# Moving the store of the masked adjacency chunks in the first layer's loop from the GpSimd queue to the ScalarE queue

A Trainium2 kernel in raw Bass, reviewed for correctness before it was run.

## The reference

~~~python
import numpy as np
import jax
import jax.numpy as jnp
def _softmax(x, axis=-1):
    return jax.nn.softmax(x, axis=axis)
def _gelu(x):
    return jax.nn.gelu(x, approximate=True)
def _silu(x):
    return jax.nn.silu(x)
def _sigmoid(x):
    return jax.nn.sigmoid(x)
def _layernorm(x, axis=-1, eps=1e-05):
    m = jnp.mean(x, axis=axis, keepdims=True)
    v = jnp.var(x, axis=axis, keepdims=True)
    return (x - m) / jnp.sqrt(v + eps)
def _scatter_add(tgt, idx, src, axis=0):
    return tgt.at[idx].add(src)
def _segment_sum(src, seg, n):
    return jax.ops.segment_sum(src, seg, n)
kernel_name = 'mk_adj_seq_d2_adj_r2_e6bbbb'
def setup_inputs(seed: int=0):
    np.random.seed(seed)
    _w = jnp.asarray
    def _rec_inputs():
        import jax
        import jax.numpy as jnp
        _gk = jax.random.key(seed)
        x = -0.0005207 + 1.001 * jax.random.normal(jax.random.fold_in(_gk, 1), (128, 64, 128), jnp.float32)
        _a = jax.random.bernoulli(jax.random.fold_in(_gk, 2), 0.0625, (128, 64, 64))
        _a = jnp.logical_or(_a, jnp.swapaxes(_a, -1, -2))
        _a = jnp.logical_or(_a, jnp.eye(64, dtype=bool))
        _af = _a.astype(jnp.float32)
        _af = _af * jax.random.uniform(jax.random.fold_in(_gk, 3), (128, 64, 64), jnp.float32, 0.05, 0.000488281)
        adj = _af
        return (x, adj)
    x, adj = _rec_inputs()
    def _L0_gnn_setup():
        import jax, jax.numpy as jnp
        import numpy as np
        EPS = 0.001
        key = jax.random.key(seed)
        k1, k2, k3, k4 = jax.random.split(key, 4)
        B, N, F = (8, 1024, 128)
        x = jax.random.normal(k1, (B, N, F), dtype=jnp.float32)
        a = jax.random.uniform(k2, (B, N, N), dtype=jnp.float32) / N
        W = jax.random.normal(k3, (F, F), dtype=jnp.float32) * (1.0 / np.sqrt(F))
        b = jnp.zeros((F,), dtype=jnp.float32)
        gamma = jnp.ones((F,), dtype=jnp.float32)
        beta = jnp.zeros((F,), dtype=jnp.float32)
        return {'x': x, 'a': a, 'W': W, 'b': b, 'gamma': gamma, 'beta': beta}
    _L0_gnn_all = _L0_gnn_setup()
    _L0_gnn_in = {k: v for k, v in _L0_gnn_all.items() if k in ('W', 'b', 'gamma', 'beta')}
    del _L0_gnn_all
    def _L1_gnn_setup():
        import jax, jax.numpy as jnp
        import numpy as np
        B, N, D, H = (32, 64, 128, 128)
        LN_EPS = 1e-05
        def _mlp(x, W1, b1, g, beta, W2, b2):
            h = x @ W1 + b1
            mu = jnp.mean(h, axis=-1, keepdims=True)
            var = jnp.var(h, axis=-1, keepdims=True)
            h = (h - mu) * jax.lax.rsqrt(var + LN_EPS) * g + beta
            h = jax.nn.gelu(h, approximate=False)
            return h @ W2 + b2
        key = jax.random.key(seed)
        ks = jax.random.split(key, 10)
        s = lambda fan_in: 1.0 / np.sqrt(fan_in)
        return {'slots': jax.random.normal(ks[0], (B, N, D), dtype=jnp.float32), 'adjacency': jax.random.uniform(ks[1], (B, N, N), dtype=jnp.float32), 'We1': jax.random.uniform(ks[2], (2 * D, H), minval=-s(2 * D), maxval=s(2 * D), dtype=jnp.float32), 'be1': jnp.zeros((H,), jnp.float32), 'ge': jnp.ones((H,), jnp.float32), 'bge': jnp.zeros((H,), jnp.float32), 'We2': jax.random.uniform(ks[3], (H, D), minval=-s(H), maxval=s(H), dtype=jnp.float32), 'be2': jnp.zeros((D,), jnp.float32), 'Wn1': jax.random.uniform(ks[4], (2 * D, H), minval=-s(2 * D), maxval=s(2 * D), dtype=jnp.float32), 'bn1': jnp.zeros((H,), jnp.float32), 'gn': jnp.ones((H,), jnp.float32), 'bgn': jnp.zeros((H,), jnp.float32), 'Wn2': jax.random.uniform(ks[5], (H, D), minval=-s(H), maxval=s(H), dtype=jnp.float32), 'bn2': jnp.zeros((D,), jnp.float32)}
    _L1_gnn_all = _L1_gnn_setup()
    _L1_gnn_in = {k: v for k, v in _L1_gnn_all.items() if k in ('We1', 'be1', 'ge', 'bge', 'We2', 'be2', 'Wn1', 'bn1', 'gn', 'bgn', 'Wn2', 'bn2')}
    del _L1_gnn_all
    return {'x': x, 'adj': adj, 'L0_gnn_W': _L0_gnn_in['W'], 'L0_gnn_b': _L0_gnn_in['b'], 'L0_gnn_gamma': _L0_gnn_in['gamma'], 'L0_gnn_beta': _L0_gnn_in['beta'], 'L1_gnn_We1': _L1_gnn_in['We1'], 'L1_gnn_be1': _L1_gnn_in['be1'], 'L1_gnn_ge': _L1_gnn_in['ge'], 'L1_gnn_bge': _L1_gnn_in['bge'], 'L1_gnn_We2': _L1_gnn_in['We2'], 'L1_gnn_be2': _L1_gnn_in['be2'], 'L1_gnn_Wn1': _L1_gnn_in['Wn1'], 'L1_gnn_bn1': _L1_gnn_in['bn1'], 'L1_gnn_gn': _L1_gnn_in['gn'], 'L1_gnn_bgn': _L1_gnn_in['bgn'], 'L1_gnn_Wn2': _L1_gnn_in['Wn2'], 'L1_gnn_bn2': _L1_gnn_in['bn2']}
def reference(x, adj, L0_gnn_W, L0_gnn_b, L0_gnn_gamma, L0_gnn_beta, L1_gnn_We1, L1_gnn_be1, L1_gnn_ge, L1_gnn_bge, L1_gnn_We2, L1_gnn_be2, L1_gnn_Wn1, L1_gnn_bn1, L1_gnn_gn, L1_gnn_bgn, L1_gnn_Wn2, L1_gnn_bn2):
    import jax
    import jax.numpy as jnp
    def _L0_gnn_ref(x, a, W, b, gamma, beta):
        import jax, jax.numpy as jnp
        import numpy as np
        EPS = 0.001
        h = jnp.einsum('bnm,bmf->bnf', a, x @ W) + b
        mu = jnp.mean(h, axis=1, keepdims=True)
        var = jnp.var(h, axis=1, keepdims=True)
        hn = (h - mu) * jax.lax.rsqrt(var + EPS) * gamma + beta
        s = hn * jax.nn.sigmoid(hn)
        return s + x
    def _L1_gnn_ref(slots, adjacency, We1, be1, ge, bge, We2, be2, Wn1, bn1, gn, bgn, Wn2, bn2):
        import jax, jax.numpy as jnp
        import numpy as np
        B, N, D, H = (32, 64, 128, 128)
        LN_EPS = 1e-05
        def _mlp(x, W1, b1, g, beta, W2, b2):
            h = x @ W1 + b1
            mu = jnp.mean(h, axis=-1, keepdims=True)
            var = jnp.var(h, axis=-1, keepdims=True)
            h = (h - mu) * jax.lax.rsqrt(var + LN_EPS) * g + beta
            h = jax.nn.gelu(h, approximate=False)
            return h @ W2 + b2
        b, n, d = slots.shape
        ei = jnp.broadcast_to(slots[:, :, None, :], (b, n, n, d))
        ej = jnp.broadcast_to(slots[:, None, :, :], (b, n, n, d))
        edge_feat = jnp.concatenate([ei, ej], axis=-1)
        edge_out = _mlp(edge_feat, We1, be1, ge, bge, We2, be2)
        mask = 1.0 - jnp.eye(n, dtype=slots.dtype)
        w = adjacency * mask
        messages = jnp.einsum('bij,bijd->bid', w, edge_out)
        node_input = jnp.concatenate([slots, messages], axis=-1)
        delta = _mlp(node_input, Wn1, bn1, gn, bgn, Wn2, bn2)
        return slots + delta
    x = _L0_gnn_ref(x, adj, L0_gnn_W, L0_gnn_b, L0_gnn_gamma, L0_gnn_beta)
    x = _L1_gnn_ref(x, adj, L1_gnn_We1, L1_gnn_be1, L1_gnn_ge, L1_gnn_bge, L1_gnn_We2, L1_gnn_be2, L1_gnn_Wn1, L1_gnn_bn1, L1_gnn_gn, L1_gnn_bgn, L1_gnn_Wn2, L1_gnn_bn2)
    return x
_drawn_inputs = setup_inputs
def setup_inputs(seed=0):
    import zlib
    import numpy as np
    out = dict(_drawn_inputs(seed))
    spreads = {'L0_gnn_b': (0.0, 0.8),
     'L0_gnn_gamma': (1.0, 0.2),
     'L0_gnn_beta': (0.0, 0.1),
     'L1_gnn_be1': (0.0, 0.8),
     'L1_gnn_ge': (1.0, 0.6),
     'L1_gnn_bge': (0.0, 0.8),
     'L1_gnn_be2': (0.0, 0.713),
     'L1_gnn_bn1': (0.0, 0.1),
     'L1_gnn_gn': (1.0, 0.2),
     'L1_gnn_bgn': (0.0, 0.27),
     'L1_gnn_bn2': (0.0, 0.1)}
    factors = {}
    for name, (base, spread) in spreads.items():
        noise = np.random.default_rng([zlib.crc32(name.encode()), seed]).standard_normal(out[name].shape)
        drawn = base * np.exp(spread * noise) if base else spread * noise
        out[name] = jnp.asarray(drawn.astype(out[name].dtype))
    for name, factor in factors.items():
        out[name] = (out[name] * factor).astype(out[name].dtype)
    return out
~~~

## The kernel before

This version passed the check below.

Parts that the change does not touch are left out, as marked.

~~~python
from contextlib import ExitStack
import numpy as np
import concourse.bass as bass
from concourse import mybir
F32 = mybir.dt.float32
F32R = mybir.dt.float32r
ACT = mybir.ActivationFunctionType
ALU = mybir.AluOpType
AX = mybir.AxisListType
P = 128
NB = 128
N = 64
D = 128
GB = 4
NG = NB // GB
JH = 2
JW = N // JH
Q = P // JW
T = N // Q
GE = JH * GB * T
CH = 512
NC = NB * N // CH
PAIRS = CH // P
EPS0, EPS1 = 1e-3, 1e-5
C_ID, C_OFF, C_OFFE, C_CEN, C_NB, C_BM, C_ROW, C_SEL = 0, 128, 256, 384, 512, 1024, 1032, 1034
C_ALL = C_SEL + T * P
TB = 4
AW = N // TB
R_B, R_A, R_S, R_C = 0, 2 * JW, 2 * JW + 2 * AW, 2 * JW + 2 * AW + 4 * GB
R_END = R_C + 2
CT = 2
CW = CT * GB * D
CK = JH * T // CT
LAG = 4
RING = 8
OPERAND = {c: (c,) for c in range(GB)}
TURN = 7
# ... lines 38 to 74 left out
def build(nc, x, adj, consts, w, out):
    with ExitStack() as ctx:
        def sb(name, shape, dt=F32):
            return ctx.enter_context(nc.sbuf_tensor(name, shape, dt))
        def sem(name):
            return ctx.enter_context(nc.semaphore(name))
        psum = ctx.enter_context(nc.psum_tensor("psum", [P, 8 * 512], F32))
        bank = [psum[:, 512 * i:512 * i + 512] for i in range(8)]
        x1T = sb("x1T", [P, NB * N])
        hT = sb("hT", [P, NB * N])
        wE = sb("wE", [P, NG * GE])
        rE = sb("rE", [P, NG * GE])
        cst = sb("cst", [P, C_SEL])
        wt = {n: sb(n, [P, D]) for n in ("W", "Wa", "Wb", "We2", "Wna", "Wnb", "Wn2", "Wag", "Wbg")}
        ge_b = sb("ge_b", [P, D])
        bge_b = sb("bge_b", [P, D])
        be2_b = sb("be2_b", [P, D])
        cols = sb("cols", [P, 16])
        B0, GAM, BET, BE1, BN1, GN, BGN, BE1C, BN1C, EPSC, BN2, MEAN4 = 0, 1, 2, 3, 4, 5, 6, 7, 8, 9, 11, 12
        ones = sb("ones", [P, D])
        bn1_b = sb("bn1_b", [P, D])
        ident = cst[:, C_ID:C_ID + P]
        pick = [sb(f"pick{i}", [P, T * P], F32R) for i in range(JH)]
        nodes = [sb(f"nodes{i}", [P, TB * GB * D], F32R) for i in range(JH)]
        big = sb("big", [P, RING * CW])
        wblk = sb("wblk", [P, JH * GB * T * 32])
        Xf = sb("Xf", [P, GB * D])
        X2 = [sb(f"X2_{i}", [P, 2 * GB * D], F32R) for i in range(2)]
        Xhi = [x2[:, 0:GB * D] for x2 in X2]
        Xlo = [x2[:, GB * D:2 * GB * D] for x2 in X2]
        x1s = sb("x1s", [P, GB * N])
        gs = sb("gs", [P, 2 * D])
        adM_d = nc.dram_tensor("adM_d", [NC, P, CH], F32, kind="Internal").ap()
        s_d = nc.dram_tensor("s_d", [NG, JH, 2, GB * T, P], F32, kind="Internal").ap()
        x_d = nc.dram_tensor("x_d", [NG, 2 * P, GB * D], F32, kind="Internal").ap()
        w_in, c_in, w_ready, w_psum, w_cols, w_row, w_done = map(sem, ("w_in", "c_in", "w_ready", "w_psum", "w_cols", "w_row", "w_done"))
        col_of = {"L0_gnn_b": B0, "L0_gnn_gamma": GAM, "L0_gnn_beta": BET, "L1_gnn_be1": BE1,
                  "L1_gnn_bn1": BN1, "L1_gnn_gn": GN, "L1_gnn_bgn": BGN, "L1_gnn_bn2": BN2}
        turned = big[:, 2048:2048 + 2 * D]
        with nc.Block() as block:
            @block.sync
            def _(sp):
                n = 0
                for dst, src in ([(cst[:], consts[:, 0:C_SEL]), (big[:, 0:T * P], consts[:, C_SEL:C_ALL]),
                                  (wt["W"][:], w["L0_gnn_W"]), (wt["Wa"][:], w["L1_gnn_We1"][0:D, :]),
                                  (wt["Wb"][:], w["L1_gnn_We1"][D:2 * D, :]), (wt["We2"][:], w["L1_gnn_We2"]),
                                  (wt["Wna"][:], w["L1_gnn_Wn1"][0:D, :]), (wt["Wnb"][:], w["L1_gnn_Wn1"][D:2 * D, :]),
                                  (wt["Wn2"][:], w["L1_gnn_Wn2"]),
                                  (ge_b[:], w["L1_gnn_ge"].partition_broadcast(P)),
                                  (bge_b[:], w["L1_gnn_bge"].partition_broadcast(P)),
                                  (be2_b[:], w["L1_gnn_be2"].partition_broadcast(P))]):
                    sp.dma_start(dst, src).then_inc(w_in, 16)
                    n += 16
                assert n == 16 * 12
            @block.gpsimd
            def _(pool):
                for name, c in col_of.items():
                    pool.dma_start(cols[:, c:c + 1], w[name].unsqueeze(1)).then_inc(c_in, 16)
            @block.tensor
            def _(pe):
                pe.wait_ge(w_in, 192)
                pe.wait_ge(c_in, 128)
                pe.matmul(bank[0][:, 0:2], cst[:, C_CEN:C_CEN + P], cols[:, BE1:BE1 + 2], start=True, stop=True).then_inc(w_psum, 1)
                pe.wait_ge(w_cols, 1)
                pe.matmul(bank[1][:, 0:D], cols[:, BE1C:BE1C + 1].broadcast_to([P, P]), ident, start=True, stop=True).then_inc(w_psum, 1)
                pe.matmul(bank[4][:, 0:D], cols[:, BN1C:BN1C + 1].broadcast_to([P, P]), ident, start=True, stop=True)
                pe.transpose(bank[2][:, 0:D], wt["We2"][:], ident)
                pe.transpose(bank[2][:, D:2 * D], be2_b[:], ident).then_inc(w_psum, 1)
                pe.wait_ge(w_cols, 2)
                pe.matmul(bank[3][:, 0:D], turned[:, 0:D], wt["Wnb"][:], start=True, stop=True, skip_group_check=True)
                pe.matmul(bank[3][:, D:2 * D], turned[:, D:2 * D], wt["Wnb"][:], start=False, stop=True,
                          skip_group_check=True).then_inc(w_psum, 1)
            @block.scalar
            def _(act):
                act.wait_ge(w_in, 192)
                for jh in range(JH):
                    act.copy(pick[jh][0:R_END, :], big[0:R_END, 0:T * P]).then_inc(w_done, 1)
                act.wait_ge(w_row, 6 + 2 * GB)
                act.copy(nodes[1][R_S:R_END, :].rearrange("p (b n) -> p b n", b=TB),
                         big[R_S:R_END, 5400:5400 + GB * D].unsqueeze(1).broadcast_to([R_END - R_S, TB, GB * D]))
            @block.vector
            def _(v):
                v.memset(ones[:], 1.0)
                v.memset(wblk[:], 0.0)
                v.memset(cols[:, EPSC:EPSC + 1], EPS0)
                v.memset(cols[:, EPSC + 1:EPSC + 2], EPS1).then_inc(w_ready, 1)
                v.wait_ge(w_in, 192)
                r = 1
                for i, name in enumerate(("Wa", "Wb", "Wna", "Wnb")):
                    m = cols[:, MEAN4 + i:MEAN4 + i + 1]
                    v.tensor_reduce(m, wt[name][:], AX.X, ALU.add).then_inc(w_ready, 1)
                    v.wait_ge(w_ready, r + 1)
                    v.tensor_scalar(m, m, 1.0 / D, None, ALU.mult).then_inc(w_ready, 1)
                    v.wait_ge(w_ready, r + 2)
                    v.tensor_scalar(wt[name][:], wt[name][:], m, None, ALU.subtract).then_inc(w_ready, 1)
                    r += 3
                v.wait_ge(w_ready, r)
                v.tensor_tensor(wt["Wag"][:], wt["Wa"][:], ge_b[:], ALU.mult)
                v.tensor_tensor(wt["Wbg"][:], wt["Wb"][:], ge_b[:], ALU.mult)
                v.wait_ge(w_psum, 1)
                v.tensor_copy(cols[:, BE1C:BE1C + 2], bank[0][:, 0:2]).then_inc(w_cols, 1)
                v.wait_ge(w_psum, 2)
                v.wait_ge(w_psum, 3)
                v.tensor_copy(turned, bank[2][:, 0:2 * D]).then_inc(w_cols, 1)
                rows = slice(R_S, R_END)
                be1_g, row_b = big[rows, 4800:4800 + D], big[rows, 4600:4600 + D]
                v.tensor_tensor(be1_g, bank[1][rows, 0:D], ge_b[rows, :], ALU.mult).then_inc(w_row, 1)
                v.wait_ge(w_psum, 4)
                v.tensor_copy(bn1_b[:], bank[4][:, 0:D])
                v.tensor_copy(wt["We2"][:], bank[3][:, 0:D])
                v.tensor_copy(be2_b[:], bank[3][:, D:2 * D])
                v.wait_ge(w_row, 1)
                v.tensor_scalar(be1_g, be1_g, cst[rows, C_ROW + 1:C_ROW + 2], None, ALU.mult).then_inc(w_row, 1)
                v.wait_ge(w_row, 2)
                v.scalar_tensor_tensor(out=row_b, in0=bge_b[rows, :], scalar=cst[rows, C_ROW:C_ROW + 1], in1=be1_g,
                                       op0=ALU.mult, op1=ALU.add).then_inc(w_row, 1)
                v.wait_ge(w_row, 3)
                hi, lo, hi_g = big[rows, 5000:5000 + D], big[rows, 5200:5200 + D], big[rows, 5400:5400 + GB * D]
                v.tensor_copy(nodes[0][rows, 0:D], row_b).then_inc(w_row, 1)
                v.wait_ge(w_row, 4)
                v.tensor_copy(hi, nodes[0][rows, 0:D].bitcast(F32)).then_inc(w_row, 1)
                v.wait_ge(w_row, 5)
                v.tensor_tensor(lo, row_b, hi, ALU.subtract).then_inc(w_row, 1)
                for g in range(GB):
                    v.tensor_scalar(hi_g[:, D * g:D * g + D], hi, cst[rows, C_BM + g:C_BM + g + 1], None, ALU.mult).then_inc(w_row, 1)
                v.wait_ge(w_row, 6 + GB)
                for g in range(GB):
                    v.scalar_tensor_tensor(out=hi_g[:, D * g:D * g + D], in0=lo, scalar=cst[rows, C_BM + 4 + g:C_BM + 5 + g],
                                           in1=hi_g[:, D * g:D * g + D], op0=ALU.mult, op1=ALU.add).then_inc(w_row, 1)
                v.wait_ge(w_row, 6 + 2 * GB)
                v.tensor_copy(nodes[0][rows, :].rearrange("p (b n) -> p b n", b=TB),
                              hi_g.unsqueeze(1).broadcast_to([R_END - R_S, TB, GB * D]))
        xin = [hT[:, CH * k:CH * k + CH] for k in range(NC)]
        adin = [big[:, 512 * i:512 + 512 * i] for i in range(4)]
        lin = [rE[:, 256 * k:256 + 256 * k] for k in range(NC)]
        adT = [big[:, 2560 + 512 * i:3072 + 512 * i] for i in range(2)]
        adM = [big[:, 3584 + 512 * i:4096 + 512 * i] for i in range(2)]
        yT = [big[:, 4608 + 512 * i:5120 + 512 * i] for i in range(2)]
        bn = wblk[:, 0:NB * 6]
        sc = Xf
        in0 = [sem(f"in0_{i}") for i in range(2)]
        z0, t_done, xT_done, adT_done, y_done, yT_done, h_done, hT_done, bn_done, adM_out = map(
            sem, ("z0", "t_done", "xT_done", "adT_done", "y_done", "yT_done", "h_done", "hT_done", "bn_done", "adM_out"))
        x_rows = x.rearrange("b n d -> (b n) d")
        t_banks = [(bank[0], bank[1], bank[2]), (bank[5], bank[6], bank[7])]
        with nc.Block() as block:
            @block.sync
            def _(sp):
                sp.wait_ge(z0, 1)
                for k2 in range(NC // 2):
                    p = k2 % 2
                    if k2 >= 2:
                        sp.wait_ge(t_done, 2 * k2 - 2)
                    sp.dma_start(hT[:, 2 * CH * k2:2 * CH * k2 + 2 * CH].rearrange("p (c d) -> p c d", d=D),
                                 x_rows[2 * CH * k2:2 * CH * k2 + 2 * CH, :].rearrange("(c p) d -> p c d", p=P)).then_inc(in0[p], 16)
                    for b2 in range(2):
                        sp.dma_start(big[N * b2:N * b2 + N, 2 * CH * p:2 * CH * p + 2 * CH]
                                     .rearrange("p (c b j) -> p c b j", b=2, j=N)[:, :, b2, :],
                                     adj[16 * k2:16 * k2 + 16].rearrange("(c b) i j -> b i c j", b=2)[b2]).then_inc(in0[p], 16)
                    for k in (2 * k2, 2 * k2 + 1):
                        for jh in range(JH):
                            sp.dma_start(lin[k][:, P * jh:P * jh + P].rearrange("p (q j) -> p q j", q=Q),
                                         adj[8 * k:8 * k + 8].rearrange("g (t q) (h j) -> h (g t) q j", q=Q, h=JH)[jh]).then_inc(in0[p], 16)
            @block.tensor
            def _(pe):
                def turn(k):
                    p = k % 4
                    x_bank, ad_bank, lin_bank = t_banks[k % 2]
                    pe.wait_ge(in0[k // 2 % 2], 112 * (k // 4 + 1))
                    if k >= 2:
                        pe.wait_ge(xT_done, k - 1)
                        pe.wait_ge(adT_done, k - 1)
                    for c in range(4):
                        pe.transpose(x_bank[:, 128 * c:128 * c + 128], xin[k][:, 128 * c:128 * c + 128], ident)
                        pe.transpose(ad_bank[:, 128 * c:128 * c + 128], adin[p][:, 128 * c:128 * c + 128], ident)
                    for jh in range(JH):
                        last = pe.transpose(lin_bank[:, P * jh:P * jh + P], lin[k][:, P * jh:P * jh + P], ident)
                    last.then_inc(t_done, 1)
                def neighbours(k):
                    p = k % 2
                    pe.wait_ge(adT_done, k + 1)
                    if k >= 1:
                        pe.wait_ge(yT_done, k)
                    for c in range(4):
                        last = pe.matmul(bank[3][:, 128 * c:128 * c + 128], xin[k][:, 128 * c:128 * c + 128],
                                         adT[p][:, 128 * c:128 * c + 128], start=True, stop=True)
                    last.then_inc(y_done, 1)
                def product(k):
                    pe.wait_ge(yT_done, k + 1)
                    if k >= 1:
                        pe.wait_ge(hT_done, k)
                    pe.matmul(bank[4][:], wt["W"][:], yT[k % 2], start=True, stop=True).then_inc(h_done, 1)
                for k in range(NC + 2):
                    if k < NC:
                        turn(k)
                    if 1 <= k <= NC:
                        neighbours(k - 1)
                    if k >= 2:
                        product(k - 2)
            @block.scalar
            def _(act):
                for k in range(NC + 2):
                    if k < NC:
                        act.wait_ge(t_done, k + 1)
                        act.copy(x1T[:, CH * k:CH * k + CH], t_banks[k % 2][0][:]).then_inc(xT_done, 1)
                    if 1 <= k <= NC:
                        act.wait_ge(y_done, k)
                        if k >= 3:
                            act.wait_ge(h_done, k - 2)
                        act.copy(yT[(k - 1) % 2], bank[3][:]).then_inc(yT_done, 1)
                    if k >= 2:
                        act.wait_ge(h_done, k - 1)
                        act.activation(hT[:, CH * (k - 2):CH * (k - 1)], bank[4][:], ACT.Identity,
                                       bias=cols[:, B0:B0 + 1]).then_inc(hT_done, 1)
            @block.vector
            def _(v):
                for k in range(NC + 2):
                    p = k % 2
                    if k < NC:
                        v.wait_ge(t_done, k + 1)
                        if k >= 2:
                            v.wait_ge(y_done, k - 1)
                            v.wait_ge(adM_out, 16 * (k - 1))
                        _, ad_bank, lin_bank = t_banks[p]
                        v.tensor_copy(adT[p], ad_bank[:])
                        v.tensor_tensor(adM[p].rearrange("p (c n) -> p c n", n=P), ad_bank[:].rearrange("p (c n) -> p c n", n=P),
                                        cst[:, C_OFF:C_OFF + P].unsqueeze(1).broadcast_to([P, PAIRS, P]), ALU.mult)
                        v.tensor_tensor(wE[:, 256 * k:256 * k + 256].rearrange("p (c h r) -> p c h r", c=2, h=JH),
                                        lin_bank[:, 0:256].rearrange("p (h c r) -> p c h r", c=2, h=JH),
                                        cst[:, C_OFFE:C_OFFE + P].rearrange("p (h r) -> p h r", h=JH)
                                        .unsqueeze(1).broadcast_to([P, 2, JH, GB * T]), ALU.mult).then_inc(adT_done, 1)
                    if k >= 2:
                        v.wait_ge(hT_done, k - 1)
                        for b in range(8 * (k - 2), 8 * (k - 1)):
                            last = v.bn_stats(bn[:, 6 * b:6 * b + 6], hT[:, N * b:N * b + N])
                        last.then_inc(bn_done, 1)
            @block.gpsimd
            def _(pool):
                pool.memset(big[:, 0:4 * CH], 0.0).then_inc(z0, 1)
                for k in range(NC):
                    pool.wait_ge(adT_done, k + 1)
                    if k >= 1:
                        pool.wait_ge(adM_out, 16 * k)
                    pool.dma_start(adM_d[k], adM[k % 2]).then_inc(adM_out, 16)
                pool.wait_ge(adM_out, 16 * NC)
        a_dve, a_var, a_sd = map(sem, ("a_dve", "a_var", "a_sd"))
        with nc.Block() as block:
            @block.vector
            def _(v):
                n = 0
                def then(ins):
                    nonlocal n
                    n += 1
                    ins.then_inc(a_dve, 1)
                    v.wait_ge(a_dve, n)
                st = bn.rearrange("p (b s) -> p b s", s=6)
                me, ve, mo, vo = (st[:, :, i] for i in (1, 2, 4, 5))
                mean, var, tmp = big[:, 0:128], big[:, 128:256], big[:, 256:384]
                scale, shift = sc[:, 0:128], sc[:, 128:256]
                then(v.tensor_tensor(mean, me, mo, ALU.add))
                then(v.tensor_tensor(tmp, me, mo, ALU.subtract))
                then(v.tensor_tensor(tmp, tmp, tmp, ALU.mult))
                then(v.tensor_tensor(var, ve, vo, ALU.add))
                then(v.tensor_scalar(var, var, 1.0 / N, None, ALU.mult))
                then(v.tensor_scalar(mean, mean, 0.5, None, ALU.mult))
                v.scalar_tensor_tensor(out=var, in0=tmp, scalar=0.25, in1=var, op0=ALU.mult, op1=ALU.add).then_inc(a_var, 1)
                v.wait_ge(a_sd, 1)
                then(v.reciprocal(scale, tmp))
                then(v.tensor_scalar(scale, scale, cols[:, GAM:GAM + 1], None, ALU.mult))
                then(v.tensor_tensor(tmp, mean, scale, ALU.mult))
                v.tensor_scalar(shift, tmp, -1.0, cols[:, BET:BET + 1], ALU.mult, ALU.add)
            @block.scalar
            def _(act):
                act.wait_ge(a_var, 1)
                act.activation(big[:, 256:384], big[:, 128:256], ACT.Sqrt, bias=cols[:, EPSC:EPSC + 1]).then_inc(a_sd, 1)
        AT = [big[:, 0 + 512 * i:512 + 512 * i] for i in range(2)]
        BT = [big[:, 1024 + 512 * i:1536 + 512 * i] for i in range(2)]
        A2 = [big[:, 2048 + 512 * i:2560 + 512 * i] for i in range(2)]
        B2 = [big[:, 3072 + 512 * i:3584 + 512 * i] for i in range(2)]
        nbs = [big[:, 4096 + 4 * i:4100 + 4 * i] for i in range(2)]
        b2s = [big[:, 4112 + 16 * i:4128 + 16 * i] for i in range(2)]
        sE = hT[:, 0:NG * GE]
        ab_psum, ab_done, nb_psum, nb_done, gram_done, add_done, var_done, sq_done, st_psum, st_hi, st_done = map(
            sem, ("ab_psum", "ab_done", "nb_psum", "nb_done", "gram_done", "add_done", "var_done", "sq_done",
                  "st_psum", "st_hi", "st_done"))
        s_out = [sem(f"s_out{i}") for i in range(2)]
        hm_done, hn_done, silu_done, x1_done = map(sem, ("hm_done", "hn_done", "silu_done", "x1_done"))
        def store_s(sp, k):
            sp.wait_ge(st_done, 2 * k + 2)
            for part, src in enumerate((Xhi[k % 2], Xlo[k % 2])):
                for jh in range(JH):
                    sp.dma_start(s_d[4 * k:4 * k + 4, jh, part].rearrange("c r e -> r c e"),
                                 src[GB * T * jh:GB * T * (jh + 1), :].bitcast(F32).rearrange("p (c e) -> p c e", e=P)
                                 ).then_inc(s_out[k % 2], 16)
        half = lambda k: slice(256 * (k % 2), 256 * (k % 2) + 256)
        with nc.Block() as block:
            @block.gpsimd
            def _(pool):
                pool.memset(wblk[:], 0.0)
            @block.tensor
            def _(pe):
                def ab(k):
                    pe.wait_ge(x1_done, k + 1)
                    if k >= 2:
                        pe.wait_ge(ab_done, 4 * k - 4)
                    a_bank, b_bank = bank[4 * (k % 2)], bank[4 * (k % 2) + 1]
                    pe.matmul(a_bank[:], wt["Wa"][:], x1T[:, CH * k:CH * k + CH], start=True, stop=True)
                    pe.matmul(b_bank[:], wt["Wb"][:], x1T[:, CH * k:CH * k + CH], start=True, stop=True).then_inc(ab_psum, 1)
                def gram(k):
                    p = k % 2
                    pe.wait_ge(ab_done, 4 * k + 4)
                    if k >= 2:
                        pe.wait_ge(var_done, k - 1)
                    for gg in range(2):
                        if gg == 1:
                            if k >= 1:
                                pe.wait_ge(add_done, 2 * k - 1)
                            for c in range(PAIRS):
                                last = pe.matmul(bank[6][:, c:c + 1], B2[p][:, P * c:P * c + P], ones[:, 0:1],
                                                 start=(c == 0), stop=True, skip_group_check=True)
                            last.then_inc(nb_psum, 1)
                        o = bank[2 + p][:, 128 * gg:128 * gg + 128]
                        view = lambda m: m[:, 256 * gg:256 * gg + 256].rearrange("p (g t q) -> p q g t", g=GB, q=Q)
                        for q in range(Q):
                            pe.matmul(o[JW * q:JW * q + JW, :], ones[:, 0:JW],
                                      view(A2[p])[:, q].unsqueeze(1).broadcast_to([P, JH, GB, T]),
                                      start=(gg == 0), stop=False, skip_group_check=True)
                        for jh in range(JH):
                            for g in range(GB):
                                for q in range(Q):
                                    c0 = (jh * GB + g) * T
                                    b0 = 256 * gg + N * g + JW * jh
                                    pe.matmul(o[JW * q:JW * q + JW, c0:c0 + T], BT[p][:, b0:b0 + JW],
                                              view(AT[p])[:, q, g], start=False, stop=True, skip_group_check=True)
                    pe.wait_ge(nb_done, k + 1)
                    for b in range(2):
                        for jh in range(JH):
                            o = bank[6][:, 64:80].rearrange("p (c h d b) -> p h b c d", h=JH, d=2, b=2)[:, jh, b]
                            m = C_NB + (b * JH + jh) * P
                            last = pe.matmul(o, cst[:, m:m + P], nbs[p].rearrange("p (c d) -> p c d", d=2),
                                             start=(b + jh == 0), stop=True, skip_group_check=True)
                    last.then_inc(gram_done, 1)
                def turn(k):
                    pe.wait_ge(sq_done, k + 1)
                    if k >= 1:
                        pe.wait_ge(st_done, k)
                    for c in range(2):
                        last = pe.transpose(bank[7][:, 256 * (k % 2) + P * c:256 * (k % 2) + P * c + P],
                                            sE[:, 256 * k + P * c:256 * k + P * c + P], ident)
                    last.then_inc(st_psum, 1)
                for k in range(NC + 3):
                    if k < NC:
                        ab(k)
                    if 1 <= k <= NC:
                        gram(k - 1)
                    if k >= 3:
                        turn(k - 3)
            @block.scalar
            def _(act):
                def silu(k):
                    h = hT[:, CH * k:CH * k + CH]
                    act.wait_ge(hn_done, k + 1)
                    act.activation(h, h, ACT.Silu).then_inc(silu_done, 1)
                silu(0)
                silu(1)
                for k in range(NC + 4):
                    if k < NC:
                        p = k % 2
                        a_bank, b_bank = bank[4 * p], bank[4 * p + 1]
                        act.wait_ge(ab_psum, k + 1)
                        if k >= 2:
                            act.wait_ge(gram_done, k - 1)
                        act.mul(AT[p], a_bank[:], 2.0).then_inc(ab_done, 1)
                        act.activation(A2[p], a_bank[:], ACT.Square).then_inc(ab_done, 1)
                        act.activation(BT[p], b_bank[:], ACT.Identity, bias=cols[:, BE1C:BE1C + 1]).then_inc(ab_done, 1)
                        act.activation(B2[p], b_bank[:], ACT.Square, bias=cols[:, BE1C:BE1C + 1]).then_inc(ab_done, 1)
                    if 2 <= k <= NC + 1:
                        act.wait_ge(var_done, k - 1)
                        act.activation(sE[:, 256 * (k - 2):256 * (k - 1)], rE[:, 256 * (k - 2):256 * (k - 1)], ACT.Sqrt,
                                       bias=cols[:, EPSC + 1:EPSC + 2]).then_inc(sq_done, 1)
                    if k >= 4:
                        batch = (k - 4) // 2
                        act.wait_ge(st_psum, k - 3)
                        if batch >= 2:
                            act.wait_ge(s_out[batch % 2], 64 * (batch // 2))
                        act.copy(Xhi[batch % 2][:, half(k - 4)], bank[7][:, half(k - 4)]).then_inc(st_hi, 1)
                    if k + 2 < NC:
                        silu(k + 2)
            @block.vector
            def _(v):
                def normalise(k):
                    h = hT[:, CH * k:CH * k + CH].rearrange("p (b n) -> p b n", n=N)
                    nb = CH // N
                    scale, shift = (sc[:, 128 * i + nb * k:128 * i + nb * k + nb].unsqueeze(2).broadcast_to([P, nb, N]) for i in range(2))
                    v.tensor_tensor(h, h, scale, ALU.mult).then_inc(hm_done, 1)
                    v.wait_ge(hm_done, k + 1)
                    v.tensor_tensor(h, h, shift, ALU.add).then_inc(hn_done, 1)
                def add_x(k):
                    c = slice(CH * k, CH * k + CH)
                    v.wait_ge(silu_done, k + 1)
                    v.tensor_tensor(x1T[:, c], x1T[:, c], hT[:, c], ALU.add).then_inc(x1_done, 1)
                for k in range(3):
                    normalise(k)
                add_x(0)
                add_x(1)
                for k in range(NC + 3):
                    if k < NC:
                        c = slice(256 * k, 256 * k + 256)
                        v.wait_ge(nb_psum, k + 1)
                        v.tensor_copy(nbs[k % 2], bank[6][:, 0:PAIRS]).then_inc(nb_done, 1)
                    if k + 2 < NC:
                        add_x(k + 2)
                    if k + 3 < NC:
                        normalise(k + 3)
                    if k >= 3:
                        batch = (k - 3) // 2
                        v.wait_ge(st_hi, k - 2)
                        v.tensor_tensor(Xlo[batch % 2][:, half(k - 3)], bank[7][:, half(k - 3)],
                                        Xhi[batch % 2][:, half(k - 3)].bitcast(F32), ALU.subtract).then_inc(st_done, 1)
                    if k < NC:
                        v.wait_ge(gram_done, k + 1)
                        b2 = bank[6][:, 64:80]
                        v.tensor_copy(b2s[k % 2], b2).then_inc(add_done, 1)
                        v.wait_ge(add_done, 2 * k + 1)
                        v.tensor_tensor(rE[:, c].rearrange("p (c t) -> p c t", t=T),
                                        bank[2 + k % 2][:, 0:256].rearrange("p (c t) -> p c t", t=T),
                                        b2s[k % 2].unsqueeze(2).broadcast_to([P, 2 * JH * GB, T]), ALU.add).then_inc(add_done, 1)
                        v.wait_ge(add_done, 2 * k + 2)
                        v.tensor_scalar(rE[:, c], rE[:, c], 1.0 / D, 0.0, ALU.mult, ALU.max).then_inc(var_done, 1)
                    if 1 <= k <= NC:
                        v.wait_ge(sq_done, k)
                        v.reciprocal(rE[:, 256 * (k - 1):256 * k], sE[:, 256 * (k - 1):256 * k])
            @block.sync
            def _(sp):
                for k in range(NC // 2 - 1):
                    store_s(sp, k)
        gsT = hT
        z = [big[:, CW * i:CW * i + CW] for i in range(RING)]
        hbuf = [psum[:, CW * i:CW * i + CW] for i in range(2)]
        psS, psX, psT = bank[4:6], bank[6], bank[7]
        op_in = [sem(f"op_in{i}") for i in range(JH)]
        x_out = sem("x_out")
        (x1s_ready, x_psum, xf_ready, x_lo, w_blk, h_ready, z_ready, g_ready, sum_done, gs_ready,
         gsT_psum, gsT_ready) = map(sem, ("x1s_ready", "x_psum", "xf_ready", "x_lo", "w_blk", "h_ready", "z_ready",
                                          "g_ready", "sum_done", "gs_ready", "gsT_psum", "gsT_ready"))
        def chunk(c):
            return c // (CK // JH), CT * (c % (CK // JH))
        with nc.Block() as block:
# ... lines 523 to 554 left out
            LOADS = 4 * 16
            @block.gpsimd
            def _(pool):
                def operand(g):
                    pool.wait_ge(x_psum, g)
                    pool.tensor_copy(x1s[:], x1T[:, bass.ds(g * (GB * N), GB * N)]).then_inc(x1s_ready, 1)
                    pool.wait_ge(x1s_ready, g + 1)
                def split(g, par):
                    pool.wait_ge(xf_ready, g + 1)
                    pool.tensor_tensor(Xlo[par], Xf[:], Xhi[par].bitcast(F32), ALU.subtract).then_inc(x_lo, 1)
                    pool.wait_ge(x_lo, g + 1)
                def weights(g, jh):
                    if not (isinstance(g, int) and g < 1):
                        pool.wait_ge(sum_done, g * CK + (CK // JH * (jh + 1) - CK))
                    half = GB * T * 32
                    for q in range(Q):
                        src = wE[JW * q:JW * q + JW, bass.ds(g * GE + GB * T * jh, GB * T)].rearrange("p (g h t) -> p g h t", g=GB, h=2)
                        whole = wblk[JW * q:JW * q + JW, half * jh:half * jh + half]
                        dst = bass.AP(whole.tensor, whole.offset + 8 * q,
                                      [list(whole.ap[0]), [T * 32, GB], [8 * 32, 2], [33, 8]])
                        pool.tensor_copy(dst, src).then_inc(w_blk, 1)
                        pool.wait_ge(w_blk, g * (2 * Q) + (Q * jh + q + 1))
                def group(g, par, last=False):
                    weights(g, 0)
# ... lines 579 to 584 left out
                group(0, 0)
                with pool.Fori(0, NG // 2 - 1) as i:
                    group(i * 2 + 1, 1)
                    group(i * 2 + 2, 0)
# ... lines 589 to 721 left out
        with nc.Block() as block:
            @block.sync
            def _(sp):
                for k in range(NC):
                    if k >= 4:
                        sp.wait_ge(n_psum, k - 3)
                    sp.dma_start(adm[k % 4], adM_d[k]).then_inc(ad_in[k % 4], 16)
            @block.tensor
            def _(pe):
# ... lines 731 to 844 left out
NAMES = ["L0_gnn_W", "L0_gnn_b", "L0_gnn_gamma", "L0_gnn_beta", "L1_gnn_We1", "L1_gnn_be1", "L1_gnn_ge", "L1_gnn_bge",
         "L1_gnn_We2", "L1_gnn_be2", "L1_gnn_Wn1", "L1_gnn_bn1", "L1_gnn_gn", "L1_gnn_bgn", "L1_gnn_Wn2", "L1_gnn_bn2"]
def kernel(**inputs):
# ... lines 848 to 852 left out
    ap = {n: nc.dram_tensor(n, a.shape, mybir.dt.from_np(a.dtype), kind="ExternalInput").ap() for n, a in arrays.items()}
    out = nc.dram_tensor("out", (NB, N, D), F32, kind="ExternalOutput").ap()
# ... lines 855 to 858 left out
~~~

## The change

The masked, transposed adjacency chunks `adM` are spilled to `adM_d` for the last phase. The change issues these 16 stores from ScalarE's hardware descriptor queue, inside the loop that already follows VectorE's progress, and leaves GpSimd only the initial memset. Each store is started as soon as `adT_done` shows its chunk is written, so it overlaps the copies and matmuls of the same trip. One wait after the loop still holds the block until all stores have landed.

~~~diff
--- before.py
+++ after.py
@@ -277,16 +277,19 @@
                     if k < NC:
                         act.wait_ge(t_done, k + 1)
                         act.copy(x1T[:, CH * k:CH * k + CH], t_banks[k % 2][0][:]).then_inc(xT_done, 1)
                     if 1 <= k <= NC:
+                        act.wait_ge(adT_done, k)
+                        act.dma_start(adM_d[k - 1], adM[(k - 1) % 2]).then_inc(adM_out, 16)
                         act.wait_ge(y_done, k)
                         if k >= 3:
                             act.wait_ge(h_done, k - 2)
                         act.copy(yT[(k - 1) % 2], bank[3][:]).then_inc(yT_done, 1)
                     if k >= 2:
                         act.wait_ge(h_done, k - 1)
                         act.activation(hT[:, CH * (k - 2):CH * (k - 1)], bank[4][:], ACT.Identity,
                                        bias=cols[:, B0:B0 + 1]).then_inc(hT_done, 1)
+                act.wait_ge(adM_out, 16 * NC)
             @block.vector
             def _(v):
                 for k in range(NC + 2):
                     p = k % 2
@@ -310,14 +313,8 @@
                         last.then_inc(bn_done, 1)
             @block.gpsimd
             def _(pool):
                 pool.memset(big[:, 0:4 * CH], 0.0).then_inc(z0, 1)
-                for k in range(NC):
-                    pool.wait_ge(adT_done, k + 1)
-                    if k >= 1:
-                        pool.wait_ge(adM_out, 16 * k)
-                    pool.dma_start(adM_d[k], adM[k % 2]).then_inc(adM_out, 16)
-                pool.wait_ge(adM_out, 16 * NC)
         a_dve, a_var, a_sd = map(sem, ("a_dve", "a_var", "a_sd"))
         with nc.Block() as block:
             @block.vector
             def _(v):
~~~

## The check

The check is the build for the chip, then a run in the instruction-level simulator with its race detector on. The run must end, and the outputs must be finite and agree with the reference within bounds. The ways it can end:

A. it passes
B. a data race: two accesses to the same memory (SBUF, PSUM or DRAM) that nothing orders, a PSUM bank conflict among them
C. a semaphore race: a wait that different increments can meet, or an increment or clear that is not ordered with a wait and can change what the wait sees
D. deadlock or hang: instructions wait on each other for ever, whether the build finds the cycle, the simulator stops, or the run times out
E. NaN or inf turns up in an output or on the way
F. wrong values: finite, but they differ from the reference by more than the check allows
G. a read of memory that was never written or still holds another tile's data, or an access out of bounds
H. the build refuses the kernel: no space, an operand or instruction that the hardware rules do not allow, or a check of the builder such as low-precision accumulation
I. the chip stops the program with an error

## The review, before the run

The sizes are `NC = 128*64/512 = 16` chunks. `adM` has two buffers of [128, 512] fp32, and one semaphore, `adM_out`, counts all 16 stores.

**Producer to store.** VectorE writes `adM[p]`, and a later instruction of the same trip increments `adT_done`. ScalarE waits `act.wait_ge(adT_done, k)` before it stores chunk k-1. This is the same guard GpSimd used (`adT_done, k + 1` for chunk k). Safe.

**Store to buffer reuse.** At trip k VectorE overwrites `adM[k % 2]`, last read by store k-2. Its only guard is `v.wait_ge(adM_out, 16 * (k - 1))`. That count means "stores 0..k-2 have landed" only if store k-1 cannot have contributed before they landed.

The old GpSimd loop made this true. It ran `pool.wait_ge(adM_out, 16 * k)` before issuing store k, so one store at a time was in flight on the semaphore. The new ScalarE code has no such wait.

The first trips:
- At ScalarE trip 1, after `adT_done >= 1`, store 0 of `adM[0]` is issued.
- ScalarE then waits for `y_done >= 1`. At trip 2 it waits for `t_done >= 3` and `adT_done >= 2`, and issues store 1 of `adM[1]`. None of these waits depends on store 0 landing: VectorE's trip 1 has no `adM_out` wait, because of `if k >= 2`.
- VectorE's trip 2 waits for `adM_out >= 16` and then rewrites `adM[0]`.

By then both stores can be in flight. The value 16 can come from store 0 alone, from store 1 alone, or from a mixture such as 10 + 6.

In general, issuing store k-1 needs `adT_done >= k`. That carries VectorE's trip k-1 wait of `16*(k-2)`, which covers store k-3 at most. Store k-2 is never ordered before store k-1, so the ambiguity holds for k = 2..15.

Sharing the ScalarE queue does not rescue it. The Trainium skill's page "DMA: Bandwidth & Descriptors" says a DMA's 16 increments come from engines that finish independently. It also says completion is not FIFO per issuing engine, and that two DMAs in flight on one semaphore can satisfy a wait early. A 128-partition store uses all 16 engines, so a fast engine can add store 1's increment before a slow one adds store 0's.

The consequence would be VectorE writing `adM[0]` while store 0 still reads it. The underlying hazard is therefore also a data race, but the ambiguous wait comes first. Actual timing may hide it, since a 256 KiB store may finish within a trip, but an ordering-based detector does not depend on that.

**Other DMA semaphores.** `in0` is split by parity, and its refill waits on `t_done`, after the earlier count of 112 was consumed. `s_out` is also split by parity and waited for in full batches. `w_in` is waited for only at its total. `adM_out` is now the one semaphore waited on partway with two transfers outstanding.

**Final wait.** `act.wait_ge(adM_out, 16 * NC)` asks for 256, the sum of 16 stores. It can be met only by all of them, so the later reads of `adM_d` are safe.

**Deadlock.** ScalarE's new wait for `adT_done >= k` precedes `y_done >= k`, which already needs `adT_done >= k` through `neighbours(k-1)`. VectorE's trip k-1 needs only stores through k-3, issued by ScalarE trip k-2. No cycle.

**GpSimd.** It keeps the memset and `z0`.

**Build rules, shapes, numerics.** A plain SBUF-to-DRAM fp32 store from ScalarE uses the hardware path, with no cast. Source and destination are both [128, 512]. PSUM use and arithmetic are unchanged.

The least trusted place is VectorE's `adM_out` wait, together with the unserialised `act.dma_start(adM_d[k - 1], ...)`.

Chances: A 0.12, B 0.12, C 0.72, D 0.01, E 0.005, F 0.01, G 0.005, H 0.005, I 0.005.

Forecast: C

## The result

The version failed with a semaphore race.

~~~text
SemaphoreRace: DVE (I-743) waits for semaphore $118 adM_out >= 16, which can be met by Activation (I-592) (incremented it to 16) and also by Activation (I-598) (incremented it to 32): on hardware the wait may pass after either.
~~~

## The repair

A later version passed the same check. Against the failing version:

~~~diff
--- before.py
+++ after.py
@@ -207,20 +207,21 @@
         xin = [hT[:, CH * k:CH * k + CH] for k in range(NC)]
         adin = [big[:, 512 * i:512 + 512 * i] for i in range(4)]
         lin = [rE[:, 256 * k:256 + 256 * k] for k in range(NC)]
         adT = [big[:, 2560 + 512 * i:3072 + 512 * i] for i in range(2)]
         adM = [big[:, 3584 + 512 * i:4096 + 512 * i] for i in range(2)]
         yT = [big[:, 4608 + 512 * i:5120 + 512 * i] for i in range(2)]
         bn = wblk[:, 0:NB * 6]
         sc = Xf
         in0 = [sem(f"in0_{i}") for i in range(2)]
-        z0, t_done, xT_done, adT_done, y_done, yT_done, h_done, hT_done, bn_done, adM_out = map(
-            sem, ("z0", "t_done", "xT_done", "adT_done", "y_done", "yT_done", "h_done", "hT_done", "bn_done", "adM_out"))
+        z0, t_done, xT_done, adT_done, y_done, yT_done, h_done, hT_done, bn_done = map(
+            sem, ("z0", "t_done", "xT_done", "adT_done", "y_done", "yT_done", "h_done", "hT_done", "bn_done"))
+        adM_out = [sem(f"adM_out{i}") for i in range(2)]
         x_rows = x.rearrange("b n d -> (b n) d")
         t_banks = [(bank[0], bank[1], bank[2]), (bank[5], bank[6], bank[7])]
         with nc.Block() as block:
             @block.sync
             def _(sp):
                 sp.wait_ge(z0, 1)
                 for k2 in range(NC // 2):
                     p = k2 % 2
                     if k2 >= 2:
@@ -273,37 +274,38 @@
                         product(k - 2)
             @block.scalar
             def _(act):
                 for k in range(NC + 2):
                     if k < NC:
                         act.wait_ge(t_done, k + 1)
                         act.copy(x1T[:, CH * k:CH * k + CH], t_banks[k % 2][0][:]).then_inc(xT_done, 1)
                     if 1 <= k <= NC:
                         act.wait_ge(adT_done, k)
-                        act.dma_start(adM_d[k - 1], adM[(k - 1) % 2]).then_inc(adM_out, 16)
+                        act.dma_start(adM_d[k - 1], adM[(k - 1) % 2]).then_inc(adM_out[(k - 1) % 2], 16)
                         act.wait_ge(y_done, k)
                         if k >= 3:
                             act.wait_ge(h_done, k - 2)
                         act.copy(yT[(k - 1) % 2], bank[3][:]).then_inc(yT_done, 1)
                     if k >= 2:
                         act.wait_ge(h_done, k - 1)
                         act.activation(hT[:, CH * (k - 2):CH * (k - 1)], bank[4][:], ACT.Identity,
                                        bias=cols[:, B0:B0 + 1]).then_inc(hT_done, 1)
-                act.wait_ge(adM_out, 16 * NC)
+                for p in range(2):
+                    act.wait_ge(adM_out[p], 16 * (NC // 2))
             @block.vector
             def _(v):
                 for k in range(NC + 2):
                     p = k % 2
                     if k < NC:
                         v.wait_ge(t_done, k + 1)
                         if k >= 2:
                             v.wait_ge(y_done, k - 1)
-                            v.wait_ge(adM_out, 16 * (k - 1))
+                            v.wait_ge(adM_out[p], 16 * (k // 2))
                         _, ad_bank, lin_bank = t_banks[p]
                         v.tensor_copy(adT[p], ad_bank[:])
                         v.tensor_tensor(adM[p].rearrange("p (c n) -> p c n", n=P), ad_bank[:].rearrange("p (c n) -> p c n", n=P),
                                         cst[:, C_OFF:C_OFF + P].unsqueeze(1).broadcast_to([P, PAIRS, P]), ALU.mult)
                         v.tensor_tensor(wE[:, 256 * k:256 * k + 256].rearrange("p (c h r) -> p c h r", c=2, h=JH),
                                         lin_bank[:, 0:256].rearrange("p (h c r) -> p c h r", c=2, h=JH),
                                         cst[:, C_OFFE:C_OFFE + P].rearrange("p (h r) -> p h r", h=JH)
                                         .unsqueeze(1).broadcast_to([P, 2, JH, GB * T]), ALU.mult).then_inc(adT_done, 1)
                     if k >= 2:
~~~

## Why

**The lines at fault.** ScalarE now issues each store with `act.dma_start(adM_d[k - 1], adM[(k - 1) % 2]).then_inc(adM_out, 16)`. All 16 stores add to the one semaphore `adM_out`. VectorE guards the reuse of `adM[k % 2]` with `v.wait_ge(adM_out, 16 * (k - 1))`, which is meant to say that stores 0 to k-2 have landed. It says so only if store k-1 cannot add anything before those have landed.

The removed GpSimd loop gave that guarantee. It ran `pool.wait_ge(adM_out, 16 * k)` before issuing store k, so only one store was in flight at a time. The change moved the store but did not carry this wait across.

**How the message arises.**
1. The threshold in the message is 16. Since 16 * (k - 1) = 16 only for k = 2, the waiter is VectorE's trip 2, about to rewrite `adM[0]`. It needs store 0.
2. ScalarE issues store 0 in its trip 1, after `adT_done >= 1`.
3. ScalarE issues store 1 in its trip 2, after `adT_done >= 2`. VectorE reaches that value at the end of its trip 1, which has no `adM_out` wait because of `if k >= 2`.
4. Nothing between the two stores waits for store 0 to land. Increments of store 1 can therefore stand in for missing increments of store 0, and a count of 16 no longer shows that store 0 has landed.

The message names two Activation increments, to 16 and to 32, six instruction numbers apart. From the store of trip 1 to the store of trip 2 there are also six steps, if each wait counts as one instruction: the `y_done` wait, the `yT` copy, the `t_done` wait, the `x1T` copy, the `adT_done` wait and the store. So I-592 and I-598 fit stores 0 and 1.

**The repair.** `adM_out` becomes two semaphores. Three lines do the work:
- the list `adM_out = [sem(f"adM_out{i}") for i in range(2)]`;
- the increment on `adM_out[(k - 1) % 2]`;
- the wait `v.wait_ge(adM_out[p], 16 * (k // 2))`.

At trip k the earlier stores of that parity number k // 2: one at k = 2 and k = 3, two at k = 4. The next store of the same parity is store k. It needs `adT_done >= k + 1`, which VectorE signals only after this wait. Each semaphore therefore has at most one store in flight, and the count can be met in only one way.

This is a cure, since the wait now proves that the right buffer has been read out. It also lets two stores overlap, which the GpSimd loop did not allow.

The trimmed `map(sem, ...)` tuple and the closing loop `act.wait_ge(adM_out[p], 16 * (NC // 2))` only follow from the split. The single closing wait for 16 * 16 = 256 was already unambiguous, because it needs every store.

**Not settled.** The tool named only the wait for 16. By the same argument the waits of trips 3 to 15 were ambiguous too, but no message shows it. Whether any value would have come out wrong is not shown. Keeping one semaphore and having ScalarE wait for the previous store before issuing the next should also remove the ambiguity, at the cost of stalling ScalarE (not run).

## On a chip

Yes, it could do harm. The Trainium skill's page "DMA: Bandwidth & Descriptors" says that a DMA's 16 increments come from engines that finish independently, and that two DMAs in flight on one semaphore can satisfy a wait early; VectorE could then overwrite `adM[0]` while store 0 still reads it, leaving wrong rows in `adM_d`. How often the timing would expose this is not shown, and nothing was run on a chip.

## The review in hindsight

The review was right in both cause and letter. One detail went too far: 16 from store 1 alone is not to be expected on a chip, since both stores use the same 16 engines and an engine's increment lands only after that engine's earlier writes; the mixture is the real case, and it is enough. The deciding step was to ask what `16 * (k - 1)` on a shared counter assumes, then to notice that `pool.wait_ge(adM_out, 16 * k)` had made it true and had no counterpart in the ScalarE loop. Tracing the first trips gave the exact pair of stores: trip 1 of VectorE has no `adM_out` wait, so store 1 can be issued before store 0 has landed, and trip 2's wait for 16 is the first ambiguous one. That is the threshold in the tool's message.

It also closed the tempting excuse that both stores share the ScalarE queue, and it separated the safe closing wait for 256 from the unsafe partial waits. It mentioned the data race underneath as a consequence, but no run shows whether the checker would have reported that as well.

## What to carry to other kernels

When a DMA is moved from one engine's stream to another, list every wait the old stream ran before issuing it; a wait that looks like mere pacing may be what gives a shared count its meaning. For every partial wait on a DMA semaphore, ask whether a later DMA on the same semaphore can be issued before the one waited for has landed. If it can, give each buffer slot its own semaphore and check that the next DMA on that slot is issued only after the wait. Sharing one queue does not put the completions in order.
